# Rescheduling the layer-norm statistics and inverse-deviation stages on the vector engine over the first four attention batches

A Trainium2 kernel in raw Bass, reviewed for correctness before it was run.

## The reference

~~~python
import numpy as np
import jax
import jax.numpy as jnp
def _softmax(x, axis=-1):
    return jax.nn.softmax(x, axis=axis)
def _gelu(x):
    return jax.nn.gelu(x, approximate=True)
def _silu(x):
    return jax.nn.silu(x)
def _sigmoid(x):
    return jax.nn.sigmoid(x)
def _layernorm(x, axis=-1, eps=1e-05):
    m = jnp.mean(x, axis=axis, keepdims=True)
    v = jnp.var(x, axis=axis, keepdims=True)
    return (x - m) / jnp.sqrt(v + eps)
def _scatter_add(tgt, idx, src, axis=0):
    return tgt.at[idx].add(src)
def _segment_sum(src, seg, n):
    return jax.ops.segment_sum(src, seg, n)
kernel_name = 'mk_flamingo_gated_d1_seqx_r4_7d5304'
def setup_inputs(seed: int=0):
    np.random.seed(seed)
    _w = jnp.asarray
    def _rec_inputs():
        import jax
        import jax.numpy as jnp
        _rk = jax.random.key(seed)
        x = -0.0002928 + 1 * jax.random.normal(jax.random.fold_in(_rk, 1), (16, 128, 256), jnp.float32)
        _lenS = 128 - jax.random.randint(jax.random.fold_in(_rk, 7), (16,), 0, max(1, 128 // 4) + 1, jnp.int32)
        _lenS2 = 128 - jax.random.randint(jax.random.fold_in(_rk, 8), (16,), 0, max(1, 128 // 4) + 1, jnp.int32)
        _ctx_1024P = jax.random.normal(jax.random.fold_in(_rk, 11), (16, 16, 256), jnp.float32)
        _ctx_1024c = jax.random.dirichlet(jax.random.fold_in(_rk, 511), 0.3 * jnp.ones((16,), jnp.float32), (16, 128))
        _ctx_1024t = jnp.einsum('bsk,bkd->bsd', _ctx_1024c, _ctx_1024P)
        _ctx_1024t = _ctx_1024t * jax.lax.rsqrt(jnp.mean(jnp.square(_ctx_1024t)) + 1e-12) * 0.953939
        ctx_1024 = -1.39393e-06 + 0.999914 * (_ctx_1024t + 0.3 * jax.random.normal(jax.random.fold_in(_rk, 611), (16, 128, 256), jnp.float32))
        _g = jax.random.normal(jax.random.fold_in(_rk, 9001), (2, 1), jnp.float32)
        _g = jnp.sign(_g) * jnp.maximum(jnp.abs(_g), 1.0) + (_g == 0) * 1.0
        g_xattn = _g[0]
        g_ffn = _g[1]
        return (x, ctx_1024, g_xattn, g_ffn)
    x, ctx_1024, g_xattn, g_ffn = _rec_inputs()
    def _L0_xattn_setup():
        import jax, jax.numpy as jnp
        import numpy as np
        NUM_HEADS = 16
        key = jax.random.key(seed)
        ks = jax.random.split(key, 8)
        B, S, E = (2, 512, 256)
        std = 0.02
        return {'q': jax.random.normal(ks[0], (B, S, E), dtype=jnp.float32), 'k': jax.random.normal(ks[1], (B, S, E), dtype=jnp.float32), 'v': jax.random.normal(ks[2], (B, S, E), dtype=jnp.float32), 'Wq': jax.random.normal(ks[3], (E, E), dtype=jnp.float32) * std, 'Wk': jax.random.normal(ks[4], (E, E), dtype=jnp.float32) * std, 'Wv': jax.random.normal(ks[5], (E, E), dtype=jnp.float32) * std, 'Wo': jax.random.normal(ks[6], (E, E), dtype=jnp.float32) * std, 'bo': jnp.zeros((E,), dtype=jnp.float32)}
    _L0_xattn_all = _L0_xattn_setup()
    _L0_xattn_in = {k: v for k, v in _L0_xattn_all.items() if k in ('Wq', 'Wk', 'Wv', 'Wo', 'bo')}
    del _L0_xattn_all
    def _L0_ffn_setup():
        import jax, jax.numpy as jnp
        import numpy as np
        DM = 256
        NEXPERTS = 32
        EXPERTSETS = 4
        EXPERTSIZE = 32
        BATCH, SEQ = (4, 512)
        key = jax.random.key(seed)
        k0, k1, k2, k3 = jax.random.split(key, 4)
        scale = 0.02
        x = jax.random.normal(k0, (BATCH, SEQ, DM), jnp.float32)
        controller = jax.random.normal(k1, (DM, NEXPERTS, EXPERTSETS), jnp.float32) * scale
        f1 = jax.random.normal(k2, (DM, NEXPERTS, EXPERTSETS, EXPERTSIZE), jnp.float32) * scale
        bias = jnp.zeros((NEXPERTS, EXPERTSETS, EXPERTSIZE), jnp.float32)
        f2 = jax.random.normal(k3, (NEXPERTS, EXPERTSETS, EXPERTSIZE, DM), jnp.float32) * scale
        return {'x': x, 'controller': controller, 'f1': f1, 'bias': bias, 'f2': f2}
    _L0_ffn_all = _L0_ffn_setup()
    _L0_ffn_in = {k: v for k, v in _L0_ffn_all.items() if k in ('controller', 'f1', 'bias', 'f2')}
    del _L0_ffn_all
    return {'x': x, 'ctx_1024': ctx_1024, 'g_xattn': g_xattn, 'g_ffn': g_ffn, 'L0_xattn_Wq': _L0_xattn_in['Wq'], 'L0_xattn_Wk': _L0_xattn_in['Wk'], 'L0_xattn_Wv': _L0_xattn_in['Wv'], 'L0_xattn_Wo': _L0_xattn_in['Wo'], 'L0_xattn_bo': _L0_xattn_in['bo'], 'L0_ffn_controller': _L0_ffn_in['controller'], 'L0_ffn_f1': _L0_ffn_in['f1'], 'L0_ffn_bias': _L0_ffn_in['bias'], 'L0_ffn_f2': _L0_ffn_in['f2']}
def reference(x, ctx_1024, g_xattn, g_ffn, L0_xattn_Wq, L0_xattn_Wk, L0_xattn_Wv, L0_xattn_Wo, L0_xattn_bo, L0_ffn_controller, L0_ffn_f1, L0_ffn_bias, L0_ffn_f2):
    import jax
    import jax.numpy as jnp
    def _L0_xattn_ref(q, k, v, Wq, Wk, Wv, Wo, bo):
        import jax, jax.numpy as jnp
        import numpy as np
        NUM_HEADS = 16
        B, S, E = q.shape
        H = NUM_HEADS
        D = E // H
        Q = (q @ Wq.T).reshape(B, S, H, D).transpose(0, 2, 1, 3)
        K = (k @ Wk.T).reshape(B, S, H, D).transpose(0, 2, 1, 3)
        V = (v @ Wv.T).reshape(B, S, H, D).transpose(0, 2, 1, 3)
        scores = jnp.einsum('bhsd,bhtd->bhst', Q, K)
        causal = jnp.tril(jnp.ones((S, S), dtype=bool))
        scores = jnp.where(causal, scores, -jnp.inf)
        scores = scores / np.sqrt(D).astype(np.float32)
        attn = jax.nn.softmax(scores, axis=-1)
        out = jnp.einsum('bhst,bhtd->bhsd', attn, V)
        out = out.transpose(0, 2, 1, 3).reshape(B, S, E)
        return out @ Wo.T + bo
    def _L0_ffn_ref(x, controller, f1, bias, f2):
        import jax, jax.numpy as jnp
        import numpy as np
        DM = 256
        NEXPERTS = 32
        EXPERTSETS = 4
        EXPERTSIZE = 32
        BATCH, SEQ = (4, 512)
        B, L, d = x.shape
        t = controller.shape[1]
        g = L // t
        grouped = x.reshape(B, g, t, d)
        logits = jnp.einsum('bgtd,des->bgtes', grouped, controller)
        tie = jnp.linspace(0.0, 1e-06, t, dtype=logits.dtype).reshape(t, 1, 1)
        logits = logits + tie
        perm = (logits == jnp.max(logits, axis=-3, keepdims=True)).astype(x.dtype)
        perm = jax.lax.stop_gradient(perm)
        dispatched = jnp.einsum('bgtd,bgtes->bgesd', grouped, perm)
        inner = jax.nn.relu(jnp.einsum('bgesd,desf->bgesf', dispatched, f1) + bias)
        intermediate = jnp.einsum('bgesf,esfd->bgesd', inner, f2)
        out = jnp.einsum('bgesd,bgtes->bgtd', intermediate, perm)
        return out.reshape(B, L, d)
    x = x + jnp.tanh(g_xattn[0]) * _L0_xattn_ref(_layernorm(x, axis=-1), ctx_1024, ctx_1024, L0_xattn_Wq, L0_xattn_Wk, L0_xattn_Wv, L0_xattn_Wo, L0_xattn_bo)
    x = x + jnp.tanh(g_ffn[0]) * _L0_ffn_ref(_layernorm(x, axis=-1), L0_ffn_controller, L0_ffn_f1, L0_ffn_bias, L0_ffn_f2)
    return x
_drawn_inputs = setup_inputs
def setup_inputs(seed=0):
    import zlib
    import numpy as np
    out = dict(_drawn_inputs(seed))
    spreads = {'L0_xattn_bo': (0.0, 0.1), 'L0_ffn_bias': (0.0, 0.553)}
    factors = {'L0_xattn_Wq': 8.0, 'L0_xattn_Wk': 8.0}
    for name, (base, spread) in spreads.items():
        noise = np.random.default_rng([zlib.crc32(name.encode()), seed]).standard_normal(out[name].shape)
        drawn = base * np.exp(spread * noise) if base else spread * noise
        out[name] = jnp.asarray(drawn.astype(out[name].dtype))
    for name, factor in factors.items():
        out[name] = (out[name] * factor).astype(out[name].dtype)
    return out
~~~

## The kernel before

This version passed the check below.

Parts that the change does not touch are left out, as marked.

~~~python
from contextlib import ExitStack
import concourse.bass as bass
from concourse import mybir
F32 = mybir.dt.float32
F32R = mybir.dt.float32r
I32 = mybir.dt.int32
BF16 = mybir.dt.bfloat16
ALU = mybir.AluOpType
ACT = mybir.ActivationFunctionType
AX_X = mybir.AxisListType.X
P = 128
NB = 16
E = 256
KH = E // P
H = 16
D = E // H
HC = 4
NC = H // HC
DP = 32
VP = 3 * D
NE, NS, F = 32, 4, 32
SLOTS = NE * NS
T = 32
NG = P // T
GROUPS = NB * NG
RING = 4
XC = 4
RSTD_STAGES = 13
EPS = 1e-5
RSQRT_SEED = float(0x5F3759DF)
NEG = -(2.0 ** 100)
def build(nc, x, ctxT, wattn, gbo, ctrl, wexp, constf, out):
    with ExitStack() as ctx:
        def sb(name, shape, dt=F32):
            return ctx.enter_context(nc.sbuf_tensor(name, shape, dt))
        def sem(name):
            return ctx.enter_context(nc.semaphore(name))
        bank = [ctx.enter_context(nc.psum_tensor(f"bank{i}", [P, 512], F32)) for i in range(8)]
# ... lines 39 to 91 left out
        ys = sb("ys", [P, 2, NG, E])
        x_loaded = [sem(f"x_loaded{i}") for i in range(NB // XC)]
        consts_loaded = sem("consts_loaded")
        maskb_ready = sem("maskb_ready")
# ... lines 96 to 160 left out
        BS, BT, BO, BK, BQ, BY = bank[0:2], bank[2], bank[3:5], bank[5], bank[6], bank[7]
        XQ = BQ[:, E:2 * E]
        block = ctx.enter_context(nc.Block())
        @block.sync
        def _(sp):
            sp.dma_start(cT[:, 0], ctxT[0]).then_inc(ctx_loaded[0], 16)
            for i in range(NB // XC):
                lo, hi = i * XC, (i + 1) * XC
                sp.dma_start(xs[:, lo:hi, :], x[lo:hi].rearrange("b s e -> s b e")).then_inc(x_loaded[i], 16)
                if i == 0:
# ... lines 171 to 192 left out
        def _(pool):
# ... lines 194 to 203 left out
            def bias_x(b):
                pool.wait_ge(xn_ready, b + 1)
                pool.tensor_tensor(xs[:, b, :], xs[:, b, :], bo_sb[:, :], ALU.add).then_inc(xb_ready, 1)
            def attend(b, k, first=False, final=False):
                for c in range(NC):
                    pool.wait_ge(p_ready, b * NC + (c + 1))
# ... lines 210 to 220 left out
            bias_x(0)
            attend(0, 0, first=True)
            with pool.Fori(0, NB // 2 - 1) as i:
                b = i * 2 + 1
                attend(b, 1)
                attend(b + 1, 0)
            attend(NB - 1, 1, final=True)
            def split_rows(b, k4):
                pool.wait_ge(rh_ready, b + 1)
# ... lines 230 to 253 left out
        def _(pe):
# ... lines 255 to 270 left out
            def scores(k, c):
                bs = BS[c % 2][:, :].rearrange("p (h t) -> p h t", h=HC)
                for j in range(P // DP):
                    r = slice(j * DP, (j + 1) * DP)
                    pe.matmul(bs[r, :, r], identb[:, r], causal, start=True, stop=False,
                              tile_position=(0, j * DP), skip_group_check=True)
                for j in range(P // DP):
                    r = slice(j * DP, (j + 1) * DP)
                    last = pe.matmul(bs[r, :, 0:(j + 1) * DP], qz[:, k, c // 2, c % 2, r],
                                     kd[:, k, c // 2, :, 0:(j + 1) * DP], start=False, stop=True,
                                     tile_position=(0, j * DP), skip_group_check=True)
                last.then_inc(s_done, 1)
            def transpose_p(c):
# ... lines 284 to 286 left out
            def weigh_v(k, c):
                odd = c % 2
                o = (c // 2) * P
                for j in range(HC):
                    last = pe.matmul(BO[k][j * DP:(j + 1) * DP, o:o + P], va[:, k, c * HC + j, D * (1 - odd):][:, 0:DP],
                                     pT[:, c % 2, j * P:(j + 1) * P], start=(odd == 0), stop=(odd == 1),
                                     tile_position=(0, j * DP), skip_group_check=True)
                last.then_inc(av_done, 1)
            def attend(b, k, first=False, second=False, third=False, final=False):
                for c in range(NC):
                    n = b * NC + c
# ... lines 298 to 303 left out
                    if not first or c == 3:
# ... lines 305 to 308 left out
                        if c == 3:
                            pe.wait_ge(v_ready, b + 1)
                            if not first and not second:
                                pe.wait_ge(onTl_ready, b - 1)
                        weigh_v(k if c == 3 else 1 - k, (c - 3) % NC)
# ... lines 314 to 316 left out
                    if c == 0 and not final:
                        pe.wait_ge(c_high, b + 2)
                        pe.wait_ge(v_ready, b + 1)
                        project(BK, wk, cT[:, 1 - k], k_done)
                    if c == 1 and not first and not second:
                        pe.wait_ge(onTl_ready, b - 1)
                        if not third:
# ... lines 324 to 350 left out
            pe.wait_ge(above_ready, 2)
            attend(0, 0, first=True)
            pe.wait_ge(w_ready, 2)
            attend(1, 1, second=True)
            attend(2, 0, third=True)
            with pe.Fori(1, (NB - 1) // 2) as i:
                b = i * 2 + 1
                attend(b, 1)
                attend(b + 1, 0)
            attend(NB - 1, 1, final=True)
            pe.wait_ge(pT_ready_dve, 2 * NB)
            weigh_v(1, 1)
# ... lines 363 to 376 left out
            BR, BL, BP = bank[0], bank[1], bank[2]
            BD = ((bank[3], bank[4]), (bank[5], bank[6]))
# ... lines 379 to 423 left out
            BH, BE = bank[0:2], bank[2:4]
# ... lines 425 to 432 left out
            def expert_out(k4):
                k = k4 % 2
                for h in range(KH):
                    last = pe.matmul(BE[k][:, h * E:(h + 1) * E], wx[:, k4, KH * P + h * P:KH * P + (h + 1) * P],
                                     hb[:, k].rearrange("p s g -> p (s g)"), start=True, stop=True)
                last.then_inc(e_done, 1)
            def expert(e, k4, loads, first=False, final=False):
# ... lines 440 to 468 left out
            def combine(b, k, early=False, final=False):
# ... lines 470 to 478 left out
                for g in range(NG):
                    last = pe.matmul(BC[k][g * T:(g + 1) * T, 0:E], pg[:, k, g * T:(g + 1) * T],
                                     ys[:, k, g, :], start=True, stop=True, tile_position=(0, g * T))
                last.then_inc(c_done, 1)
            pe.wait_ge(e_kept, NE)
            pe.wait_ge(yg_ready, 1)
            transpose_y(0)
            combine(0, 0, early=True)
            combine(1, 1, early=True)
            with pe.Fori(1, (NB - 2) // 2) as i:
                b = i * 2
                for k in range(2):
                    combine(b + k, k)
            combine(NB - 2, 0)
            combine(NB - 1, 1, final=True)
        @block.scalar
        def _(act):
# ... lines 496 to 515 left out
                act.activation(onTh[:, :, :], BO[k][:, 0:E].rearrange("p (h t) -> p h t", h=KH), ACT.Copy)\
                    .then_inc(onTh_ready, 1)
            def context_high(k):
                act.activation(cTh[:, k], cT[:, k], ACT.Copy).then_inc(c_high, 1)
            def softmax(b, k, loads=None, first=False, second=False, final=False):
                for c in range(NC):
                    n = b * NC + c
                    if not first or c >= 2:
                        act.wait_ge(pT_done, n - 1)
                    if c < 2 and not first:
                        keep_pT(c)
                    act.wait_ge(max_ready, n + 1)
                    for j in range(HC):
                        last = act.activation(pr[:, c % 2, j, :], BS[c % 2][:, j * P:(j + 1) * P], ACT.Exp,
                                              bias=nmax[:, c * HC + j:c * HC + j + 1],
                                              accum_out=psum[:, c * HC + j:c * HC + j + 1])
                    last.then_inc(p_ready, 1)
                    if c == 0 and loads is not None:
                        act.wait_ge(ctx_loaded[k], loads)
                        context_high(k)
                    if c == 2 and not final:
                        act.wait_ge(q_done, b + 2)
                        keep_q(1 - k)
                    if c == 3:
                        if not final:
                            act.wait_ge(v_done, b + 2)
                            keep_v(1 - k)
                        if not first:
                            act.wait_ge(av_done, b * NC)
                            if not second:
                                act.wait_ge(y_done, b - 1)
                            keep_onT(1 - k)
            for k in range(2):
                act.wait_ge(ctx_loaded[k], 16)
                context_high(k)
            act.wait_ge(gates_loaded, 16)
            act.activation(tg[:, :], gates_sb[:, :], ACT.Tanh).then_inc(tanh_ready, 1)
            act.wait_ge(q_done, 1)
            act.wait_ge(zeroed, 2)
            keep_q(0)
            act.wait_ge(v_done, 1)
            keep_v(0)
            softmax(0, 0, 32, first=True)
            softmax(1, 1, 32, second=True)
            softmax(2, 0, 48)
            with act.Fori(1, NB // 2 - 2) as i:
                b = i * 2 + 1
                for k in range(2):
                    softmax(b + k, 1 - k, i * 16 + (32 + 16 * k))
            softmax(NB - 3, 1, 16 * (NB // 2))
            softmax(NB - 2, 0)
            softmax(NB - 1, 1, final=True)
            act.wait_ge(pT_done, NB * NC - 1)
            keep_pT(0)
            act.wait_ge(pT_done, NB * NC)
            keep_pT(1)
            act.wait_ge(av_done, NB * NC)
            act.wait_ge(y_done, NB - 1)
            keep_onT(1)
            def keep_r():
                act.activation(rT[:, :, :], bank[0][:, 0:E].rearrange("p (h t) -> p h t", h=KH), ACT.Copy)\
                    .then_inc(rT_ready, 1)
            def keep_d(b, k):
                act.wait_ge(d_done, b + 1)
                for h in range(KH):
                    last = act.activation(routed[:, h, bass.ds(b * NG, NG), :],
                                          bank[3 + 2 * k + h][:, :].rearrange("p (g s) -> p g s", g=NG), ACT.Copy)
                last.then_inc(d_kept, 1)
            def rows_high(b, k4):
                act.wait_ge(rn_ready, b + 1)
                act.activation(rh[:, k4], xn[:, k4], ACT.Copy).then_inc(rh_ready, 1)
            def route(b, k4, left=NB):
                if left > 2:
                    rows_high(b + 2, (k4 + 2) % 4)
                    act.wait_ge(rT_done, b + 3)
                    keep_r()
                keep_d(b, k4 % 2)
            for b in range(2):
                rows_high(b, b)
                act.wait_ge(rT_done, b + 1)
                keep_r()
            with act.Fori(0, NB // 4 - 1) as i:
                b = i * 4
                for k4 in range(4):
                    route(b + k4, k4)
            for k4 in range(4):
                route(NB - 4 + k4, k4, left=4 - k4)
            with act.Fori(0, NE // 2) as i:
                e = i * 2
                for k in range(2):
                    act.wait_ge(e_done, e + (k + 1))
                    act.activation(routed[:, :, :, bass.ds((e + k) * NS, NS)],
                                   bank[2 + k][:, :].rearrange("p (h s g) -> p h g s", h=KH, s=NS), ACT.Copy)\
                        .then_inc(e_kept, 1)
            with act.Fori(0, NB // 2) as i:
                b = i * 2
                for k in range(2):
                    act.wait_ge(yT_done, b + (k + 1))
                    for q in range(2):
                        last = act.activation(ys[:, k, 2 * q:2 * q + 2, :],
                                              bank[4 + 2 * k + q][:, :].rearrange("p (g e) -> p g e", g=2), ACT.Copy)
                    last.then_inc(ys_ready, 1)
        @block.vector
        def _(dve):
            steps = [0]
            def step(ins):
                steps[0] += 1
                ins.then_inc(dve_step, 1)
            def rstd(stage, lo, hi):
                m, q, v, y, t = mv[:, lo:hi, 0], mv[:, lo:hi, 1], ve[:, lo:hi], rs[:, lo:hi], nt[:, lo:hi]
                if stage > 0:
                    dve.wait_ge(dve_step, steps[0])
                if stage == 0:
                    dve.tensor_tensor(m, stats[:, lo:hi, 1], stats[:, lo:hi, 4], ALU.add)
                    dve.tensor_tensor(q, stats[:, lo:hi, 1], stats[:, lo:hi, 4], ALU.subtract)
                    step(dve.tensor_tensor(v, stats[:, lo:hi, 2], stats[:, lo:hi, 5], ALU.add))
                elif stage == 1:
                    dve.tensor_scalar(m, m, 0.5, None, ALU.mult)
                    dve.tensor_scalar(v, v, 1.0 / E, EPS, ALU.mult, ALU.add)
                    step(dve.tensor_tensor(q, q, q, ALU.mult))
                elif stage == 2:
                    step(dve.scalar_tensor_tensor(v, q, 0.25, v, ALU.mult, ALU.add))
                elif stage == 3:
                    dve.tensor_scalar(y.bitcast(I32), v.bitcast(I32), -0.5, RSQRT_SEED, ALU.mult, ALU.add)
                    step(dve.tensor_scalar(q, v, -0.5, None, ALU.mult))
                elif stage % 3 == 1:
                    step(dve.tensor_tensor(t, q, y, ALU.mult))
                elif stage % 3 == 2:
                    step(dve.tensor_tensor(t, t, y, ALU.mult))
                else:
                    step(dve.scalar_tensor_tensor(y, t, 1.5, y, ALU.add, ALU.mult))
            def rstd_ready():
                dve.wait_ge(dve_step, steps[0])
            def statistics(lo, hi):
                for b in range(lo, hi):
                    if b == lo or b % XC == 0:
                        dve.wait_ge(x_loaded[b // XC], 16)
                    last = dve.bn_stats(stats[:, b, :], xs[:, b, :])
                step(last)
            dve.memset(warm[:, :], 0.0).then_inc(act_warm, 1)
            for c in range(2):
                dve.memset(BS[c][:, :], NEG).then_inc(above_ready, 1)
            statistics(0, XC)
            rstd_ready()
            for stage in range(RSTD_STAGES):
                rstd(stage, 0, XC)
            rstd_ready()
            def split_weight(m):
                dve.wait_ge(w_loaded[2 + m], 16)
                dve.tensor_copy(wh[:, m], w[:, 2 + m]).then_inc(w_high, 1)
                dve.wait_ge(w_high, m + 1)
                dve.tensor_tensor(wl[:, m], w[:, 2 + m], wh[:, m].bitcast(F32), ALU.subtract).then_inc(w_ready, 1)
            def normalize(b, k, ready):
                dve.tensor_scalar(xn[:, k, :], xs[:, b, :], mv[:, b, 0:1], rs[:, bass.ds(b, 1)],
                                  ALU.subtract, ALU.mult).then_inc(ready, 1)
            def keep_k(k, h):
                return dve.tensor_tensor(kd[:, k, h], BK[:, None, h * P:(h + 1) * P].to_broadcast([P, HC, P]),
                                         headmask[:, :, None].to_broadcast([P, HC, P]), ALU.mult)
            def keep_x(b):
                dve.wait_ge(xT_done, b + 1)
                dve.tensor_copy(xT[:, :, :], XQ.rearrange("p (h t) -> p h t", h=KH)).then_inc(xT_ready, 1)
            def inverse_sums(n, c):
                dve.wait_ge(p_ready, n + 1)
                dve.reciprocal(rsum[:, c * HC:(c + 1) * HC], psum[:, c * HC:(c + 1) * HC]).then_inc(rsum_ready, 1)
            def low_part(b, k):
                dve.wait_ge(onTh_ready, b + 1)
                dve.tensor_tensor(onTl[:, :, :], BO[k][:, 0:E].rearrange("p (h t) -> p h t", h=KH),
                                  onTh[:, :, :].bitcast(F32), ALU.subtract).then_inc(onTl_ready, 1)
            def residual(b):
                dve.scalar_tensor_tensor(xs[:, b, :], BY[:, 0:E], tg[:, 0:1], xs[:, b, :], ALU.mult, ALU.add)\
                    .then_inc(x1_ready, 1)
            def keep_pT(c):
                dve.tensor_copy(pT[:, c % 2, :], BT[:, :]).then_inc(pT_ready_dve, 1)
            def attend(b, k, first=False, second=False, last_but_one=False, final=False, rows=None):
                late = not first and not second
                for c in range(NC):
                    n = b * NC + c
                    dve.wait_ge(s_done, n + 1)
                    dve.tensor_reduce(nmax[:, c * HC:(c + 1) * HC], BS[c % 2][:, :].rearrange("p (j t) -> p j t", j=HC),
                                      AX_X, ALU.max, negate=True).then_inc(max_ready, 1)
                    if rows is not None:
                        rstd(3 * c, *rows)
                    if not first or c >= 1:
                        inverse_sums(n - 1, (c - 1) % NC)
                    if rows is not None:
                        rstd(3 * c + 1, *rows)
                    if c == 0 and late:
                        low_part(b - 2, k)
                    if c >= 2:
                        dve.wait_ge(pT_done, n - 1)
                        keep_pT(c)
                    if c == 0 and not final:
                        dve.wait_ge(k_done, b + 2)
                        keep_k(1 - k, 0)
                    if c == 1 and not final:
                        keep_k(1 - k, 1).then_inc(k_ready, 1)
                        keep_x(b + 1)
                    if rows is not None:
                        rstd(3 * c + 2, *rows)
                    if first:
                        statistics(XC + 3 * c, XC + 3 * (c + 1))
                    if c == 2 and late:
                        dve.wait_ge(y_done, b - 1)
                        dve.wait_ge(xb_ready, b - 1)
                        residual(b - 2)
                        dve.wait_ge(x1_ready, b - 1)
                        dve.bn_stats(stats[:, b - 2, :], xs[:, b - 2, :]).then_inc(stats_ready, 1)
                    if c == 3 and rows is not None:
                        rstd(RSTD_STAGES - 1, *rows)
                    if c == 3 and not final and not last_but_one:
                        normalize(b + 2, 0, xn_ready)
            normalize(0, 0, xn_ready)
            dve.wait_ge(consts_loaded, 16)
            dve.wait_ge(k_done, 1)
            keep_k(0, 0)
            keep_k(0, 1).then_inc(k_ready, 1)
            keep_x(0)
            split_weight(0)
            normalize(1, 0, xn_ready)
            dve.wait_ge(gates_loaded, 16)
            dve.wait_ge(tanh_ready, 1)
            dve.tensor_scalar(bo_sb[:, :], bo_sb[:, :], tg[:, 0:1], None, ALU.mult).then_inc(bo_ready, 1)
            split_weight(1)
            attend(0, 0, first=True)
            rstd_ready()
            attend(1, 1, second=True, rows=(XC, NB))
            rstd_ready()
            attend(2, 0)
            attend(3, 1)
            with dve.Fori(2, (NB - 2) // 2) as i:
                b = i * 2
                for k in range(2):
                    attend(b + k, k)
            attend(NB - 2, 0, last_but_one=True)
            dve.wait_ge(stats_ready, NB - 3)
            attend(NB - 1, 1, final=True, rows=(0, NB - 3))
            inverse_sums(NB * NC - 1, NC - 1)
            low_part(NB - 2, 0)
            def finish_attention(b):
                dve.wait_ge(y_done, b + 1)
                dve.wait_ge(xb_ready, b + 1)
                residual(b)
                dve.wait_ge(x1_ready, b + 1)
                dve.bn_stats(stats[:, b, :], xs[:, b, :]).then_inc(stats_ready, 1)
            finish_attention(NB - 2)
            rstd_ready()
            normalize(0, 0, rn_ready)
            low_part(NB - 1, 1)
            for b in range(1, 3):
                normalize(b, b, rn_ready)
            finish_attention(NB - 1)
            lg = lt[:, :].rearrange("p (g t) -> p g t", g=NG)
            def add_ramp(b):
                dve.wait_ge(lg_done, b + 1)
                dve.tensor_tensor(lt[:, :], bank[1][:, 0:P], tie, ALU.add).then_inc(lt_ready, 1)
            def pick(b, k, early):
                dve.wait_ge(lt_ready, b + 1)
                dve.tensor_reduce(gmax[:, :], lg, AX_X, ALU.max).then_inc(gmax_ready, 1)
                dve.wait_ge(gmax_ready, b + 1)
                if not early:
                    dve.wait_ge(permT_kept, b - 1)
                dve.tensor_tensor(pc[:, k, :].rearrange("p (g t) -> p g t", g=NG), lg,
                                  gmax[:, :, None].to_broadcast([P, NG, T]), ALU.is_equal).then_inc(perm_ready, 1)
            def spread(b):
                dve.wait_ge(pm_done, b + 1)
                dve.tensor_tensor(permb[:, :, :], bank[2][:, None, 0:P].to_broadcast([P, NG, P]),
                                  groupmask[:, :, None].to_broadcast([P, NG, P]), ALU.mult).then_inc(pm_ready, 1)
            def route(b, k4, early=False, left=NB, stages=()):
                spread(b)
                for stage in stages[:2]:
                    rstd(stage, NB - 3, NB)
                if left > 1:
                    add_ramp(b + 1)
                if left > 3:
                    normalize(b + 3, (k4 + 3) % 4, rn_ready)
                for stage in stages[2:]:
                    rstd(stage, NB - 3, NB)
                if left > 1:
                    pick(b + 1, (k4 + 1) % 2, early)
            add_ramp(0)
            pick(0, 0, True)
            dve.wait_ge(stats_ready, NB)
            for b in range(4):
                route(b, b, early=(b == 0), stages=range(4 * b, min(4 * b + 4, RSTD_STAGES)))
            rstd_ready()
            with dve.Fori(1, (NB - 4) // 4) as i:
                b = i * 4
                for k4 in range(4):
                    route(b + k4, k4)
            for k4 in range(4):
                route(NB - 4 + k4, k4, left=4 - k4)
            def stage(e, k):
                dve.tensor_copy(xe[:, k].rearrange("p h s g -> p h g s"),
                                routed[:, :, :, bass.ds(e * NS, NS)]).then_inc(xe_ready, 1)
            def hidden(e, k4, loads=None, early=False, left=NE):
                k = k4 % 2
                if not early:
                    dve.wait_ge(e_done, e - 1)
                dve.wait_ge(wx_loaded[k4], loads)
                dve.wait_ge(h_done, e + 1)
                for s in range(NS):
                    r = slice(s * F, (s + 1) * F)
                    last = dve.tensor_scalar(hb[r, k, s, :], bank[k][r, 0:GROUPS], wx[r, k4, KH * P + E:],
                                             0.0, ALU.add, ALU.max)
                last.then_inc(h_ready, 1)
                if left > 2:
                    stage(e + 2, k)
            dve.wait_ge(d_kept, NB)
            stage(0, 0)
            stage(1, 1)
            dve.wait_ge(zeroed, 3)
            for e in range(4):
                hidden(e, e, 16, early=(e < 2))
            with dve.Fori(1, NE // 4 - 1) as i:
                e = i * 4
                for k4 in range(4):
                    hidden(e + k4, k4, i * 16 + 16)
            for k4 in range(4):
                hidden(NE - 4 + k4, k4, 16 * (NE // 4), left=4 - k4)
            def stage_y(b, k):
                dve.tensor_copy(yg[:, k], routed[:, :, bass.ds(b * NG, NG), :]).then_inc(yg_ready, 1)
            def finish(b, k):
                dve.wait_ge(c_done, b + 1)
                dve.scalar_tensor_tensor(xs[:, b, :], bank[k][:, 0:E], tg[:, 1:2], xs[:, b, :], ALU.mult, ALU.add)\
                    .then_inc(yo_ready, 1)
            dve.wait_ge(e_kept, NE)
            stage_y(0, 0)
            stage_y(1, 1)
            for k in range(2):
                dve.wait_ge(yT_done, k + 1)
                stage_y(k + 2, k)
                finish(k, k)
            with dve.Fori(1, (NB - 2) // 2) as i:
                b = i * 2
                for k in range(2):
                    dve.wait_ge(yT_done, b + (k + 1))
                    stage_y(b + (k + 2), k)
                    finish(b + k, k)
            for k in range(2):
                finish(NB - 2 + k, k)
def constants():
    import numpy as np
    rows = np.arange(P)
    ident = np.eye(P, dtype=np.float32)
    heads = ((rows[:, None] // D) % HC == np.arange(HC)[None, :]).astype(np.float32)
    step = np.arange(T, dtype=np.float32) * (np.float32(1e-6) / np.float32(T - 1))
    ramp = np.broadcast_to(np.tile(step, NG)[None, :], (P, P))
    groups = (rows[:, None] // T == np.arange(NG)[None, :]).astype(np.float32)
    mask = np.where(np.arange(DP)[None, :] <= rows[:, None] % DP, 0.0, NEG).astype(np.float32)
    return np.concatenate([ident, heads, ramp, groups, mask], axis=1)
def kernel(**inputs):
    import numpy as _np
    import concourse.bacc as _bacc
    from concourse import mybir as _mybir
    from concourse.bass_utils import run_bass_kernel_spmd as _run
    a = {name: _np.asarray(v) for name, v in inputs.items()}
    def halves(m):
        return m.reshape(KH, P, -1).transpose(1, 0, 2)
    wo = a["L0_xattn_Wo"].T.reshape(KH, NC // KH, HC, D, E).transpose(0, 2, 1, 3, 4).reshape(E, E)
    f1 = a["L0_ffn_f1"].reshape(KH, P, NE, NS * F).transpose(2, 1, 0, 3).reshape(NE, P, KH * NS * F)
    f2 = a["L0_ffn_f2"].reshape(NE, NS * F, E)
    laid = {
        "x": a["x"],
        "ctxT": a["ctx_1024"].reshape(NB, P, KH, P).transpose(0, 3, 2, 1),
        "wattn": _np.stack([halves(m) for m in [a["L0_xattn_" + n].T for n in ("Wk", "Wq", "Wv")] + [wo]], axis=1),
        "gbo": _np.broadcast_to(_np.concatenate([a["g_xattn"], a["g_ffn"], a["L0_xattn_bo"]]), (P, 2 + E)),
        "ctrl": halves(a["L0_ffn_controller"].reshape(E, SLOTS)),
        "wexp": _np.concatenate([f1, f2, a["L0_ffn_bias"].reshape(NE, NS * F, 1)], axis=2),
        "constf": constants(),
    }
    nc = _bacc.Bacc("TRN2", target_bir_lowering=False, num_devices=1)
    arrays, args = {}, []
    for name, v in laid.items():
        v = _np.ascontiguousarray(v)
        arrays[f"in_{name}_dram"] = v
        args.append(nc.dram_tensor(f"in_{name}_dram", v.shape, _mybir.dt.from_np(v.dtype), kind="ExternalInput").ap())
    args.append(nc.dram_tensor("out_0_dram", (NB, P, E), F32, kind="ExternalOutput").ap())
    build(nc, *args)
    r = _run(nc, [arrays], core_ids=[0])
    return r.results[0]["out_0_dram"]
~~~

## The change

The vector engine took the statistics of twelve batches during the first attention batch, which delayed that batch and made it wait for every x load. The change takes only batches 4 to 7 there and moves batches 8 to 15 into the second attention batch. The rstd pipeline is split to match: rows 4 to 7 run under `attend(1, ...)` and rows 8 to 15 under `attend(3, ...)`. Each group should be ready before `normalize` first needs it.

~~~diff
--- before.py
+++ after.py
@@ -712,9 +712,11 @@
                         keep_x(b + 1)
                     if rows is not None:
                         rstd(3 * c + 2, *rows)
                     if first:
-                        statistics(XC + 3 * c, XC + 3 * (c + 1))
+                        statistics(XC + c, XC + c + 1)
+                    if second:
+                        statistics(2 * XC + 2 * c, 2 * XC + 2 * (c + 1))
                     if c == 2 and late:
                         dve.wait_ge(y_done, b - 1)
                         dve.wait_ge(xb_ready, b - 1)
                         residual(b - 2)
@@ -736,13 +738,13 @@
             dve.wait_ge(tanh_ready, 1)
             dve.tensor_scalar(bo_sb[:, :], bo_sb[:, :], tg[:, 0:1], None, ALU.mult).then_inc(bo_ready, 1)
             split_weight(1)
             attend(0, 0, first=True)
-            rstd_ready()
-            attend(1, 1, second=True, rows=(XC, NB))
+            attend(1, 1, second=True, rows=(XC, 2 * XC))
             rstd_ready()
             attend(2, 0)
-            attend(3, 1)
+            attend(3, 1, rows=(2 * XC, NB))
+            rstd_ready()
             with dve.Fori(2, (NB - 2) // 2) as i:
                 b = i * 2
                 for k in range(2):
                     attend(b + k, k)
~~~

## The check

The check is the build for the chip, then a run in the instruction-level simulator with its race detector on. The run must end, and the outputs must be finite and agree with the reference within bounds. The ways it can end:

A. it passes
B. a data race: two accesses to the same memory (SBUF, PSUM or DRAM) that nothing orders, a PSUM bank conflict among them
C. a semaphore race: a wait that different increments can meet, or an increment or clear that is not ordered with a wait and can change what the wait sees
D. deadlock or hang: instructions wait on each other for ever, whether the build finds the cycle, the simulator stops, or the run times out
E. NaN or inf turns up in an output or on the way
F. wrong values: finite, but they differ from the reference by more than the check allows
G. a read of memory that was never written or still holds another tile's data, or an access out of bounds
H. the build refuses the kernel: no space, an operand or instruction that the hardware rules do not allow, or a check of the builder such as low-precision accumulation
I. the chip stops the program with an error

## The review, before the run

The change touches only the vector queue. The buffers involved are `stats`, `mv`, `ve`, `rs`, `nt` and `xs`, and the semaphores are `dve_step` and `x_loaded`.

**Coverage of rows.** `statistics(XC + c, XC + c + 1)` for c = 0..3 gives batches 4, 5, 6, 7. `statistics(2 * XC + 2 * c, ...)` gives 8-9, 10-11, 12-13, 14-15. Every row is written once before its rstd group, so nothing unwritten is read. Each call waits on the right `x_loaded[b // XC]`, because b == lo always triggers the wait.

**Use of `rs` and `mv`.**
- `normalize(b + 2)` reads rows 2 and 3 in batches 0 and 1; the start-up group covers them.
- It reads rows 4 and 5 in batches 2 and 3, after the `rstd_ready()` that follows `attend(1, ...)`.
- It reads row 6 first inside the Fori, and row 8 at batch 6, after the new `rstd_ready()`.

The deadlines hold.

**Rows 8 to 15.** Their `bn_stats` run in `attend(1)`. The `rstd_ready()` after it waits for the full `steps[0]`, so stage 0 in `attend(3)` is ordered. The late `bn_stats(stats[:, b - 2, :])` in batches 2 and 3 writes rows 0 and 1, disjoint from rows 8 to 15.

**Counting.** `steps[0]` is a Python count. All new `step` calls are in unrolled code before the Fori, and only the vector engine increments `dve_step`. Each wait has one possible meaning. The statistics steps between rstd stages in `attend(1)` raise count and wait together, so nothing hangs.

**`xs` against Pool.** `bias_x(b)` waits on `xn_ready >= b + 1`. `normalize(b)` follows `bn_stats(b)` on the vector queue for every moved batch, so the in-place add cannot overtake the statistics.

**Rows 4 to 7 (least trust).** The old code had `rstd_ready()` between `attend(0, 0, first=True)` and `attend(1, ...)`. The new code goes straight on. `rstd` waits only under `if stage > 0:`, so stage 0 has no fence of its own. The vector queue around the seam is:

1. `bn_stats(stats[:, 7, :])` with `step`, in batch 0, c = 3
2. `normalize(2, 0, xn_ready)`, which raises `xn_ready` to 3
3. `wait_ge(s_done, 5)` and the `tensor_reduce` into `nmax`
4. `rstd(0, 4, 8)`, reading `stats[:, 4:8, 1]`, `[..., 4]`, `[..., 2]` and `[..., 5]`

The only wait between 1 and 4 is `s_done >= 5`, so the question is whether it carries the order. Those are the scores of batch 1, chunk 0. They need K and Q of batch 1 and a free `BS[0]`, whose previous user was chunk 2. All of that traces to vector instructions before item 1: `keep_k`, `keep_x` and the c = 2 maximum.

Apart from its own `dve_step` increment, the first signal that would imply item 1 has finished is `xn_ready` = 3. It serves the batch 2 transpose and bias, and nothing visible feeds it into `s_done` 5. The wait in `rstd` stage 1 comes after the reads have been issued.

Program order on the vector queue does not close this. The Trainium skill's VectorE page says the drain does not make a same-engine read-after-write safe and that a semaphore is wanted. It also says one intervening op removed the stale read in measurement, so silicon and simulated values may well be right. That is timing, not an ordering edge.

The kernel fences this hazard elsewhere: `wait_ge(x1_ready, ...)` before `bn_stats`, `wait_ge(w_high, m + 1)`, `wait_ge(gmax_ready, b + 1)`, and `wait_ge(stats_ready, NB - 3)` before the later rstd group. A race detector that honours only semaphore edges should report `stats` row 7, written by `bn_stats` and read by the stage-0 `tensor_tensor`.

**Rest.** Dtypes and operand forms are those of the earlier version. No PSUM bank changes hands. The arithmetic per row is identical.

The doubt left is whether the detector treats vector instructions as ordered by queue position; the existing fences argue against it.

A 0.16, B 0.78, C 0.01, D 0.01, E 0.01, F 0.02, G 0.01, H 0.00, I 0.00

Forecast: B

## The result

The version failed with a data race.

~~~text
RaceCondition: Single-core race (core 0)
READ(stats) without proper synchronization with prior op WRITE(stats) which is DVE instruction #47, but this READ is only synchronized with DVE instructions through #46.
Prior Instruction I-2272 : DVE BNStats wait:S[x_loaded1]>=16 out=[dt.float32@stats_set+36:[[96, 128], [1, 6]]] in=[dt.float32@xs_set+1536:[[4096, 128], [1, 256]]]  update:S[dve_step]++1
Current Instruction I-2284 : DVE TensorTensor out=[dt.float32@mv_set+8:[[32, 128], [2, 4]]] in=[dt.float32@stats_set+25:[[96, 128], [6, 4]], dt.float32@stats_set+28:[[96, 128], [6, 4]]] op=AluOpType.add 
~~~

## The repair

A later version passed the same check. Against the failing version:

~~~diff
--- before.py
+++ after.py
@@ -733,18 +733,19 @@
             keep_k(0, 1).then_inc(k_ready, 1)
             keep_x(0)
             split_weight(0)
             normalize(1, 0, xn_ready)
             dve.wait_ge(gates_loaded, 16)
             dve.wait_ge(tanh_ready, 1)
             dve.tensor_scalar(bo_sb[:, :], bo_sb[:, :], tg[:, 0:1], None, ALU.mult).then_inc(bo_ready, 1)
             split_weight(1)
             attend(0, 0, first=True)
+            rstd_ready()
             attend(1, 1, second=True, rows=(XC, 2 * XC))
             rstd_ready()
             attend(2, 0)
             attend(3, 1, rows=(2 * XC, NB))
             rstd_ready()
             with dve.Fori(2, (NB - 2) // 2) as i:
                 b = i * 2
                 for k in range(2):
                     attend(b + k, k)
~~~

## Why

**The fault.** The change dropped the `rstd_ready()` between `attend(0, 0, first=True)` and `attend(1, 1, second=True, rows=(XC, 2 * XC))`. That line was the fence between the statistics taken in `attend(0, ...)` and the first `rstd` stage run in `attend(1, ...)`. Inside `rstd` the wait stands under `if stage > 0:`, so stage 0 reads `stats` with no wait of its own.

**Reading the message.** The write goes to `stats_set+36`. At six floats per row that is row 6, and `xs_set+1536` is 6 * 256, batch 6. It is the call `statistics(XC + c, XC + c + 1)` at c = 2 in `attend(0, ...)`. The read starts at `stats_set+25` and `+28` with `[6, 4]`, which is columns 1 and 4 of rows 4 to 7. Its output is `mv_set+8`, rows 4 to 7. It is the first `tensor_tensor` of stage 0 in `attend(1, ...)`.

**Counting the vector queue from 1.**
- #1-3 are the memsets, #4-7 the first statistics, #8-25 the thirteen stages.
- #26-35 run from `normalize(0, ...)` to the end of `split_weight(1)`.
- `attend(0)`, c = 0: maximum, `keep_k`, row 4: #36-38.
- c = 1: maximum, `inverse_sums`, `keep_k`, `keep_x`, row 5: #39-43.
- c = 2: maximum, `inverse_sums`, `keep_pT(2)`, row 6: #44-47.
- c = 3: maximum, `inverse_sums`, `keep_pT(3)`, row 7, `normalize`: #48-52.
- `attend(1)`, c = 0: maximum #53, the read #54.

This puts row 6 at #47, as the message says, and `keep_pT(2)` at #46. So the waits the vector engine had passed, up to `s_done` >= 5, prove completion through `keep_pT(2)` and no further. Row 6 and row 7 (#51) both lie beyond that point, and the detector names the first. Stage 1 does wait on `dve_step`, but only after stage 0 has issued its reads.

**The repair.** It is one line, `rstd_ready()` after `attend(0, ...)`. The Python count there is 1 (first statistics) + 13 (stages) + 4 (rows 4 to 7) = 18, so the line waits for `dve_step` >= 18. In the code shown only `step` raises `dve_step`, and row 7's `bn_stats` is its eighteenth increment. The wait therefore means that rows 4 to 7 are written before `attend(1, ...)` starts. This is a real ordering edge on the completion of the producer. It cures the hazard and does not merely silence the check.

**What has nothing to do with it.** The new split of the statistics, the ranges `(XC, 2 * XC)` and `(2 * XC, NB)`, and the added `rstd_ready()` after `attend(3, ...)` all remain in the passing version. Rows 8 to 15 are written in `attend(1, ...)` and covered by the `rstd_ready()` already following it.

**Not settled.** The tensor-engine wait through which #46 is proved complete is in lines left out. A wait on `pT_ready_dve` is the likely carrier, an inference: either before `weigh_v`, reaching `s_done` 5, or before the next transpose into `BT`, reaching the `pT_done` wait ahead of `keep_pT(3)`. Whether the simulated values were wrong is not shown, because the result printed is the race report alone. Giving stage 0 its own wait inside `rstd` should also serve (not run).

## On a chip

Stale statistics are possible in principle, because the Trainium skill's VectorE page says the drain does not make a same-engine read-after-write safe. The same page measured that one intervening vector instruction removes the stale read. Here two stand between row 7's write and the read (#52 and #53) and six after row 6's, so harm is unlikely but not excluded, and no chip run of this kernel is shown.

## The review in hindsight

The review was right. The deciding step was to write out the vector queue across the seam, see that `rstd` waits only under `if stage > 0:`, and ask whether `s_done` >= 5 proves the `bn_stats` finished. It closed that question by tracing the scores' inputs, and it did not accept program order as an edge. The existing fences, such as `wait_ge(x1_ready, ...)` before `bn_stats`, led it towards the model the detector uses.

It has one small flaw. It forecast a report on "`stats` row 7" and started its trace at row 7's write, so it never asked whether row 6 was ordered either. Its own list of what `s_done` 5 depends on ended at "the c = 2 maximum", which is #44. Row 6's `bn_stats` comes after that maximum, at #47, so the printed order of `attend` already showed that the unordered writes begin one row earlier. The list also left out `keep_pT(2)`, the #46 through which the message says the order reaches. Neither point alters the cause or the letter.

## What to carry to other kernels

When work is moved between phases, treat each removed wait as an edge and name the pairs of accesses it ordered; if a pair still exists, that wait or another edge must still order it. On the vector engine, queue position does not order a read after a write: look for a wait or an explicit drain that proves the producer complete before the read. Check the first stage of a pipelined helper in particular, since its fence may sit in the caller. For an indirect wait, count which instruction of the producing queue it really proves complete.
